# Adjacency-masked attention with normalised scores, residual add and layer norm

A Trainium2 kernel in raw Bass, and a series of changes to it. Each change is traced through the code, then its result is given.

The kernel is a set of engine programs under one `nc.Block()`, ordered against one another by semaphores. At the start the tensor engine multiplies `wq` by `wk` into banks 4 to 7; each operand is split into a `hi` part copied by the scalar engine and a `lo` remainder from a subtraction, so three matmuls stand for one product. Each batch then runs `y_products`, `s_products` and `v_products`, block products of seven rounds whose sums the vector, scalar and gpsimd engines put together. The scores are masked by the adjacency and their squares summed into a norm, `outputs` multiplies them by the values, and the vector engine adds the residual and normalises the rows. On the sync, scalar and vector engines the first and last batches are unrolled around a `Fori`, and per-batch waits add a multiple of the batch number.

## The inputs

The reference program's inputs, by name, type and shape:

~~~text
x: float32 [16, 1024, 512]
adj: float32 [1024, 1024]
L0_gnn_Wq: float32 [512, 512]
L0_gnn_Wk: float32 [512, 512]
L0_gnn_Wv: float32 [512, 512]
~~~

## The kernel

This version passes the check below. Parts that the changes do not touch are left out, as marked.

~~~python
from contextlib import ExitStack
import concourse.bass as bass
from concourse import mybir
F32 = mybir.dt.float32
BF16 = mybir.dt.bfloat16
F32R = mybir.dt.float32r
ALU = mybir.AluOpType
ACT = mybir.ActivationFunctionType
AX = mybir.AxisListType
P = 128
BANK = 512
DMA = 16
EPS = 1e-5
X11, X12, X22, S1, S2, S3, S4 = range(7)
B11, B21, B22, T1, T2, T3, T4 = range(7)
LEFT = {1: X11, 2: X12, 3: S4, 4: X22, 5: S1, 6: S2, 7: S3}
RIGHT = {1: B11, 2: B21, 3: B22, 4: T4, 5: T1, 6: T2, 7: T3}
Y_ROUNDS = (1, 5, 2, 6, 4, 7, 3)
S_ROUNDS = (1, 6, 2, 7, 5, 4, 3)
V_ROUNDS = (1, 6, 2, 7, 5, 4, 3)
X_PIECES = (X11, X22, S1, X12, S2, S3, S4)
X_SUMS = (S1, S2, S3, S4)
def adjacency_attention_layernorm(nc, x, xT, adj, wq, wk, wvT, a_kept, w_kept, out):
    B, N, D = x.shape
    KD = D // P
    MT = N // P
    HALVES = N // BANK
    Q = 32
    HT = MT // 2
    assert D == BANK and HALVES == 2 and KD == 4 and MT == 8
    Y_COUNT = 14
    S_COUNT = 28
    V_COUNT = 14
    IDLE_PRODUCTS = 11
    COPIES = (P // Q) ** 2
    SQRING = 2
    CRING = 3
    RRING = 4
    with ExitStack() as ctx:
        def sb(name, shape, dt):
            return ctx.enter_context(nc.sbuf_tensor(name, shape, dt))
        def sem(name):
            return ctx.enter_context(nc.semaphore(name))
# ... lines 44 to 62 left out
        banks = ctx.enter_context(nc.psum_tensor("banks", [P, 8, BANK], F32))
# ... lines 64 to 150 left out
        def raw_block(n, d):
            return x_raw[:, 2 * d:2 * d + 2, n * BANK:(n + 1) * BANK]
# ... lines 153 to 157 left out
        X_IN_TILE = {0: (X11, X22), 1: (S1,), 2: (X12,), 3: (S2,), 4: (S3,), 5: (S4,)}
        first_raw_of = dict(raw_of)
        first_raw_of.update({S1: rel[:, 2:4, BANK:N], S2: rel[:, HT:HT + 2, 0:BANK]})
        def c11(i):
            return rel[:, i, 0:BANK]
        def c12(i):
            return rel[:, i, BANK:N]
        def c21(i):
            return rel[:, HT + i, 0:BANK]
        def c22(i):
            return rel[:, HT + i, BANK:N]
# ... lines 169 to 171 left out
        def adj_of(m, half):
            return scr[:, adj_slot[m], half * BANK:(half + 1) * BANK]
# ... lines 174 to 181 left out
        def v_block(whole, m_half, e_half, i):
            first = HT * m_half + 2 * i
            return whole[:, first:first + 2, e_half * 2 * P:(e_half + 1) * 2 * P]
        V_BLOCKS = ((0, 0), (1, 1), (1, 0), (0, 1))
        def pair_of(ap):
            return ap.rearrange("p (m e) -> p m e", m=2)
        def y_count(b, k, j):
            return b * Y_COUNT + (2 * Y_ROUNDS.index(k) + j + 1)
        def s_count(b, k, i):
            return b * S_COUNT + (14 * (i // 2) + 2 * S_ROUNDS.index(k) + i % 2 + 1)
        def v_count(b, k, i):
            return b * V_COUNT + (2 * V_ROUNDS.index(k) + i + 1)
        square_order = []
        for pair in range(2):
            for block_name in ("m11", "m22", "m21", "m12"):
                square_order += [(block_name, 2 * pair), (block_name, 2 * pair + 1)]
        block_of = {"m11": c11, "m12": c12, "m21": c21, "m22": c22}
        masked_sem = {"m11": s_m11, "m12": s_m12, "m21": s_m21, "m22": s_m22}
        half_of = {"m11": 0, "m21": 0, "m12": 1, "m22": 1}
        firsts = {("m11", 0), ("m22", 0)}
        added_order = [s for s in square_order if s not in firsts]
        ADDED = len(added_order)
        SQUARES = len(square_order)
# ... lines 205 to 208 left out
        w_stage = rel[:, :, :].rearrange("p m (a n) -> p (m a) n", n=BANK)
        wq_raw, wk_raw, a_sums = (w_stage[:, KD * i:KD * (i + 1), :] for i in (0, 2, 3))
        def staged(first):
            return yv[:, first * BANK:(first + KD) * BANK].rearrange("p (i n) -> p i n", n=BANK)
        wq_hi, wq_lo, wk_hi, wk_lo = (staged(first) for first in (0, 8, 12, 22))
        wv_raw = res
        def wv_block(d, e):
            return wv_raw[:, 2 * d:2 * d + 2, e * 2 * P:(e + 1) * 2 * P]
        def wv_sum_block(i):
            return v_raw[:, i, :].rearrange("p (d e) -> p d e", d=2)
        wv_raw_of = {B11: wv_block(0, 0), B21: wv_block(1, 0), B22: wv_block(1, 1),
                     T1: wv_sum_block(0), T2: wv_sum_block(1), T3: wv_sum_block(2), T4: wv_sum_block(3)}
        WV_PIECES = (B11, B21, B22, T1, T3, T2, T4)
        WV_SUMS = (T1, T3, T2, T4)
        def w_v(w):
            return w.rearrange("(k p) d -> p k d", p=P)
        zeros = w_stage[:, KD, :].bitcast(BF16)
        A_BANK = 4
        def a_block(d, e):
            return banks[:, A_BANK + 2 * d:A_BANK + 2 * d + 2, e * 2 * P:(e + 1) * 2 * P]
        def a_sum_block(i):
            return a_sums[:, i, :].rearrange("p (d e) -> p d e", d=2)
        a12_raw = wk_raw[:, 1, :].rearrange("p (d e) -> p d e", d=2)
        a_raw_of = {B11: a_block(0, 0), B21: a_block(1, 0), B22: a_block(1, 1),
                    T1: a_sum_block(0), T2: a_sum_block(1), T3: a_sum_block(2), T4: a_sum_block(3)}
        A_PIECES = (B11, T1, B21, T2, T4, B22)
        A_SUMS = (T1, T3, T2, T4)
        A_HI = (B11, T1, B21, B22, T2, T3, T4)
        a_place = {q: i + 1 for i, q in enumerate(A_PIECES)}
        a_hi_place = {q: i + 1 for i, q in enumerate(A_HI)}
        a_sum_place = {q: i + 1 for i, q in enumerate(A_SUMS)}
        def cols(i):
            return slice(i * P, (i + 1) * P)
        block = ctx.enter_context(nc.Block())
        @block.sync
        def _(sp):
            def load_adj(m):
                sp.dma_start(scr[:, adj_slot[m], :], adj_v[:, m, :]).then_inc(adj_loaded[m], DMA)
            def load_x(b, halves=(1, 0)):
                for n in halves:
                    rows = slice(n * BANK, (n + 1) * BANK)
                    sp.dma_start(x_raw[:, :, rows], xT_v[b, :, :, rows]).then_inc(x_loaded[n], DMA)
            def load_res(b, t):
                sp.dma_start(res[:, t % RRING, :], x_v[b, :, t, :]).then_inc(res_loaded[t % RRING], DMA)
            for k in range(KD):
                sp.dma_start(wq_raw[:, k, :], w_v(wq)[:, k, :]).then_inc(wqk_loaded[k], DMA)
                sp.dma_start(wk_raw[:, k, :], w_v(wk)[:, k, :]).then_inc(wqk_loaded[k], DMA)
# ... lines 256 to 260 left out
            def store(b, t):
                sp.wait_ge(normed, b * MT + (t + 1))
                sp.dma_start(out_v[b, :, t, :], res[:, t % RRING, :]).then_inc(out_stored[t % RRING], DMA)
            def wait_stored(b, t):
                sp.wait_ge(out_stored[t % RRING], b * (2 * DMA) + (t // RRING + 1) * DMA)
            def batch(b, first, last):
# ... lines 267 to 300 left out
                        if t - 1 < RRING:
                            load_res(b, t - 1 + RRING)
                        elif not last:
                            load_res(b + 1, t - 1 - RRING)
                wait_stored(b, MT - 1)
                if not last:
                    load_res(b + 1, MT - 1 - RRING)
            batch(0, True, False)
            with sp.Fori(1, B - 1) as b:
                batch(b, False, False)
            batch(B - 1, False, True)
        @block.tensor
        def _(pe):
            def product(bank_ap, pairs, first, ready=None):
                on = not first
                for i, ((l_hi, l_lo), (r_hi, r_lo)) in enumerate(pairs):
                    if ready:
                        pe.wait_ge(*ready[i])
                    pe.matmul(bank_ap, l_hi, r_hi, start=first and i == 0, stop=False, skip_group_check=on)
                    pe.matmul(bank_ap, l_hi, r_lo, start=False, stop=False, skip_group_check=on)
                    mm = pe.matmul(bank_ap, l_lo, r_hi, start=False, stop=i == len(pairs) - 1, skip_group_check=on)
                return mm
            pe.wait_ge(zeros_set, 1)
            for i in range(IDLE_PRODUCTS):
                pe.matmul(bank[0], zeros[:, 0:P], zeros[:, 0:BANK], start=True, stop=True)
            for ks, js in (((0, 1), range(KD)), ((2, 3), (0, 1)), ((2, 3), (2, 3))):
                for k in ks:
                    pe.wait_ge(w_hi_made, 2 * k + 2)
                    for j in js:
                        pe.matmul(bank[A_BANK + j], wq_hi[:, k, cols(j)], wk_hi[:, k, :], start=(k == 0), stop=False,
                                  skip_group_check=True)
                    pe.wait_ge(w_split, 2 * k + 1)
                    for j in js:
                        pe.matmul(bank[A_BANK + j], wq_lo[:, k, cols(j)], wk_hi[:, k, :], start=False, stop=False,
                                  skip_group_check=True)
                    pe.wait_ge(w_split, 2 * k + 2)
                    for j in js:
                        mm = pe.matmul(bank[A_BANK + j], wq_hi[:, k, cols(j)], wk_lo[:, k, :], start=False,
                                       stop=(k == KD - 1), skip_group_check=True)
                        if k == KD - 1:
                            mm.then_inc(a_done, 1)
            def y_products(b):
                pe.wait_ge(a_loaded, b * DMA + DMA)
                for k in Y_ROUNDS:
                    left, right = LEFT[k], RIGHT[k]
                    pe.wait_ge(x_split, b * 7 + x_place[left])
                    if right == T3:
                        pe.wait_ge(a_t3_split, 1)
                    else:
                        pe.wait_ge(a_split, a_place[right])
                    if k == 6:
                        pe.wait_ge(a_sum, a_sum_place[T3])
                    for j in range(2):
                        if k == 1:
                            pe.wait_ge(o_taken, b * MT + (0 + j + 1))
                        if k == 5:
                            pe.wait_ge(o_taken, b * MT + (2 + j + 1))
                        if k == 6:
                            pe.wait_ge(o_taken, b * MT + (4 + j + 1))
                        if k == 2:
                            pe.wait_ge(y_p1, b * 2 + (j + 1))
                        if k == 4:
                            pe.wait_ge(y_w, b * 2 + (j + 1))
                        if k == 7:
                            pe.wait_ge(y_q, b * 2 + (j + 1))
                        if k == 3:
                            pe.wait_ge(y_c11, b * 2 + (j + 1))
                            pe.wait_ge(y_split[B11], b * 2 + (j + 1))
                        product(y_bank[y_into[k]][j],
                                [((a_hi[:, right, d, cols(j)], a_lo[:, right, d, cols(j)]),
                                  (x_hi[:, left, d, :], x_lo[:, left, d, :])) for d in range(2)],
                                k in (1, 5, 6, 3)).then_inc(y_done, 1)
            def s_products(b, pair):
                for k in S_ROUNDS:
                    left, right = LEFT[k], RIGHT[k]
                    if pair == 0:
                        pe.wait_ge(y_split[right], b * 2 + 2)
                    for i in (2 * pair, 2 * pair + 1):
                        j = i % 2
                        if k == 1 and pair == 0:
                            pe.wait_ge(o_taken, b * MT + (6 + j + 1))
                        if k == 1 and pair == 1:
                            pe.wait_ge(y_c22, b * 2 + (j + 1))
                        if k == 6 and pair == 0:
                            pe.wait_ge(y_c12, b * 2 + (j + 1))
                        if k == 6 and pair == 1:
                            pe.wait_ge(s_m11, b * HT + (j + 1))
                        if k == 5 and pair == 0:
                            pe.wait_ge(y_split[T3], b * 2 + (j + 1))
                        if k == 5 and pair == 1:
                            pe.wait_ge(s_c21, b * HT + (j + 1))
                        if k == 2:
# ... lines 393 to 397 left out
                        if k == 3:
                            pe.wait_ge(s_c22, b * HT + (i + 1))
                        product(s_bank[pair][s_into[k]][j],
                                [((x_hi[:, left, d, cols(i)], x_lo[:, left, d, cols(i)]),
                                  (y_hi[:, right, d, :], y_lo[:, right, d, :])) for d in range(2)],
                                k in (1, 6, 5)).then_inc(s_done, 1)
            def v_products(b):
                pe.wait_ge(w_loaded, b * DMA + DMA)
                for k in V_ROUNDS:
                    left, right = LEFT[k], RIGHT[k]
                    for i in range(2):
# ... lines 409 to 420 left out
                        if k == 3:
                            pe.wait_ge(v_c22, b * 2 + (i + 1))
                        into = pair_of(v_bank[s_into[k]][i])
                        for h in range(2):
                            rows = cols(2 * i + h)
                            mm = product(into[:, h, :],
                                         [((x_hi[:, left, d, rows], x_lo[:, left, d, rows]),
                                           (wv_hi[:, right, d, :], wv_lo[:, right, d, :])) for d in range(2)],
                                         k in (1, 6, 5) and h == 0)
                        mm.then_inc(v_done, 1)
            def outputs(b):
                v_order = (4, 5, 6, 7, 0, 1, 2, 3)
                for t in range(MT):
# ... lines 434 to 438 left out
                    if t == 0:
                        ready = [(v_split, b * MT + (5 + n // 2)) for n in range(MT)]
                    product(bank[t],
                            [((chunk_hi[c][:, m, :], chunk_lo[c][:, m, :]), (v_hi[:, m, :], v_lo[:, m, :]))
                             for m in v_order], True, ready).then_inc(o_done, 1)
            def batch(b):
                y_products(b)
                s_products(b, 0)
                s_products(b, 1)
                v_products(b)
                outputs(b)
# ... lines 450 to 452 left out
        def _(act):
            def x_piece(b, q, first=False):
                if q == X22:
                    act.wait_ge(x_loaded[1], b * DMA + DMA)
                elif q in (X11, X12):
                    act.wait_ge(x_loaded[0], b * DMA + DMA)
                elif first:
                    act.wait_ge(first_sum[q], 1)
                else:
                    act.wait_ge(x_sum, b * 4 + x_sum_place[q])
                raw = first_raw_of[q] if first else raw_of[q]
                act.activation(x_hi[:, q, :, :], raw, ACT.Copy).then_inc(x_hi_made, 1)
            for k in range(KD):
                act.wait_ge(wqk_loaded[k], 2 * DMA)
                act.activation(wq_hi[:, k, :], wq_raw[:, k, :], ACT.Copy).then_inc(w_hi_made, 1)
                act.activation(wk_hi[:, k, :], wk_raw[:, k, :], ACT.Copy).then_inc(w_hi_made, 1)
            def wv_hi_piece(i):
                q = WV_PIECES[i]
                if q in WV_SUMS:
                    act.wait_ge(wv_sum, WV_SUMS.index(q) + 1)
                else:
                    act.wait_ge(wv_loaded, 2 * DMA)
                act.wait_ge(a_stored, DMA)
                act.wait_ge(y_done, Y_COUNT)
                act.activation(wv_hi[:, q, :, :], wv_raw_of[q], ACT.Copy).then_inc(wv_hi_made, 1)
            def a_hi_piece(q):
                if q in A_SUMS:
                    act.wait_ge(a_sum, a_sum_place[q])
                else:
                    act.wait_ge(a_done, 2 if q == B11 else KD)
                act.activation(a_hi[:, q, :, :], a_raw_of[q], ACT.Copy).then_inc(a_hi_made, 1)
            x_piece(0, X11, True)
            a_hi_piece(B11)
            act.activation(a12_raw, a_block(0, 1), ACT.Copy).then_inc(a12_copied, 1)
            x_piece(0, X22, True)
            a_hi_piece(T1)
            x_piece(0, S1, True)
            x_piece(0, X12, True)
            for q in (B21, B22):
                a_hi_piece(q)
            def y_hi_piece(b, q, j, source):
                act.activation(y_hi[:, q, j, :], source, ACT.Copy).then_inc(y_hi_made[q], 1)
            def y_first(b):
                for j in range(2):
                    act.wait_ge(y_done, y_count(b, 1, j))
                    act.activation(y_p1_raw[j], y_bank["a"][j], ACT.Copy).then_inc(y_p1, 1)
            def y_blocks(b, first):
                for j in range(2):
                    act.wait_ge(y_done, y_count(b, 2, j))
                    act.activation(y_c11_raw[j], y_bank["a"][j], ACT.Copy).then_inc(y_c11, 1)
                    y_hi_piece(b, B11, j, y_bank["a"][j])
                if first:
                    a_hi_piece(T4)
                    x_piece(b, S3, True)
                    x_piece(b, S4, True)
                for j in range(2):
                    act.wait_ge(y_done, y_count(b, 4, j))
                    y_hi_piece(b, T3, j, y_bank["b"][j])
                for j in range(2):
                    act.wait_ge(y_t2, b * 2 + (j + 1))
                    y_hi_piece(b, T2, j, y_t2_raw[j])
                for j in range(2):
                    act.wait_ge(y_c22, b * 2 + (j + 1))
                    y_hi_piece(b, B22, j, y_b22_raw[j])
                for j in range(2):
                    act.wait_ge(y_c12, b * 2 + (j + 1))
                    y_hi_piece(b, B21, j, y_b21_raw[j])
            def y_t1_block(b, j):
                act.wait_ge(y_t1, b * 2 + (j + 1))
                y_hi_piece(b, T1, j, y_t1_raw[j])
            def y_last_block(b):
                for j in range(2):
                    act.wait_ge(y_t4, b * 2 + (j + 1))
                    y_hi_piece(b, T4, j, y_t4_raw[j])
            def s_copy(b, i):
                act.wait_ge(s_done, s_count(b, 1, i))
                act.activation(c21(i), s_bank[i // 2]["a"][i % 2], ACT.Copy).then_inc(s_p1, 1)
            def square(b, name, i):
                act.wait_ge(masked_sem[name], b * HT + (i + 1))
                if (name, i) in firsts:
                    act.wait_ge(blocks_turned, b * HALVES + (half_of[name] + 1))
                    target = square_sum[:, half_of[name], :]
                else:
                    n = added_order.index((name, i))
                    act.wait_ge(square_added, b * ADDED + (n + 1))
                    target = squares[:, n % SQRING, :]
                act.activation(target, block_of[name](i), ACT.Square).then_inc(squared, 1)
            def chunk(b, t):
                if t < CRING:
                    act.wait_ge(s_done, b * S_COUNT + S_COUNT)
                    for masked in (s_m11, s_m22, s_m21, s_m12):
                        act.wait_ge(masked, b * HT + HT)
                else:
                    act.wait_ge(o_done, b * MT + (t - CRING + 1))
                act.activation(chunk_hi[t % CRING], rel[:, :, cols(t)], ACT.Copy).then_inc(chunk_hi_made, 1)
            def place_quads(b, half):
                act.wait_ge(blocks_summed, b + 1)
                for to in (2 * half, 2 * half + 1):
                    for of in range(P // Q):
                        act.activation(quad_sums[Q * to:Q * (to + 1), :, of], block_sums[Q * of:Q * (of + 1), to::P // Q],
                                       ACT.Copy).then_inc(quads_placed, 1)
            def v_copy(b, i):
                act.wait_ge(v_done, v_count(b, 1, i))
                act.activation(v_p1_raw[i], v_bank["a"][i], ACT.Copy).then_inc(v_p1, 1)
            def v_hi_piece(b, block, i):
                if block == (0, 0):
                    act.wait_ge(v_done, v_count(b, 2, i))
                    source = v_bank["a"][i]
                if block == (1, 1):
                    act.wait_ge(v_c22, b * 2 + (i + 1))
                    source = v_c22_raw[i]
                if block == (1, 0):
                    act.wait_ge(v_c21, b * 2 + (i + 1))
                    source = v_p1_raw[i]
                if block == (0, 1):
                    act.wait_ge(v_c12, b * 2 + (i + 1))
                    source = v_u2_raw[i]
                act.activation(v_block(v_hi, *block, i), pair_of(source), ACT.Copy).then_inc(v_hi_made, 1)
            def batch(b, first, last):
                if not first:
                    y_first(b)
                y_blocks(b, first)
                s_copy(b, 0)
                y_t1_block(b, 0)
                s_copy(b, 1)
                y_t1_block(b, 1)
                y_last_block(b)
                for name, i in square_order[0:2]:
                    square(b, name, i)
                if first:
                    for i in range(7):
                        wv_hi_piece(i)
                for name, i in square_order[2:6]:
                    square(b, name, i)
                s_copy(b, 2)
                s_copy(b, 3)
                for name, i in square_order[6:SQUARES - 1]:
                    square(b, name, i)
                v_copy(b, 0)
                square(b, *square_order[SQUARES - 1])
                v_copy(b, 1)
                chunk(b, 0)
                v_hi_piece(b, (0, 0), 0)
                chunk(b, 1)
                v_hi_piece(b, (0, 0), 1)
                chunk(b, 2)
                place_quads(b, 0)
                for i in range(2):
                    v_hi_piece(b, (1, 1), i)
                place_quads(b, 1)
                for block in V_BLOCKS[2:]:
                    for i in range(2):
                        v_hi_piece(b, block, i)
                if not last:
                    for q in X_IN_TILE[0]:
# ... lines 608 to 614 left out
            y_first(0)
            x_piece(0, S2, True)
            for q in (T2, T3):
                a_hi_piece(q)
            batch(0, True, False)
            with act.Fori(1, B - 1) as b:
                batch(b, False, False)
            batch(B - 1, False, True)
        @block.vector
        def _(dve):
            def x_piece(b, q, first=False):
                raw = first_raw_of[q] if first else raw_of[q]
                dve.wait_ge(x_hi_made, b * 7 + x_place[q])
                dve.tensor_tensor(x_lo[:, q, :, :], raw, x_hi[:, q, :, :].bitcast(F32),
                                  ALU.subtract).then_inc(x_split, 1)
            for k in range(KD):
                dve.wait_ge(w_hi_made, 2 * k + 1)
                dve.tensor_tensor(wq_lo[:, k, :], wq_raw[:, k, :], wq_hi[:, k, :].bitcast(F32),
                                  ALU.subtract).then_inc(w_split, 1)
                dve.wait_ge(w_hi_made, 2 * k + 2)
                dve.tensor_tensor(wk_lo[:, k, :], wk_raw[:, k, :], wk_hi[:, k, :].bitcast(F32),
                                  ALU.subtract).then_inc(w_split, 1)
            def a_sum_of(q):
                if q == T1:
                    dve.wait_ge(a12_copied, 1)
                    dve.tensor_tensor(a_raw_of[T1], a12_raw, a_block(0, 0), ALU.subtract).then_inc(a_sum, 1)
                if q == T3:
                    dve.wait_ge(a_hi_made, a_hi_place[B22])
                    dve.tensor_tensor(a_raw_of[T3], a_block(1, 1), a12_raw, ALU.subtract).then_inc(a_sum, 1)
                if q == T2:
                    dve.wait_ge(a_sum, a_sum_place[T1])
                    dve.tensor_tensor(a_raw_of[T2], a_block(1, 1), a_raw_of[T1], ALU.subtract).then_inc(a_sum, 1)
                if q == T4:
                    dve.wait_ge(a_sum, a_sum_place[T2])
                    dve.tensor_tensor(a_raw_of[T4], a_raw_of[T2], a_block(1, 0), ALU.subtract).then_inc(a_sum, 1)
            def a_lo_piece(q):
                dve.wait_ge(a_hi_made, a_hi_place[q])
                if q == B11:
                    dve.wait_ge(a12_copied, 1)
                if q == B21:
                    dve.wait_ge(a_hi_made, a_hi_place[B22])
                dve.tensor_tensor(a_lo[:, q, :, :], a_raw_of[q], a_hi[:, q, :, :].bitcast(F32),
                                  ALU.subtract).then_inc(a_split, 1)
            x_piece(0, X11, True)
            a_lo_piece(B11)
            a_sum_of(T1)
            x_piece(0, X22, True)
            a_lo_piece(T1)
            x_piece(0, S1, True)
            x_piece(0, X12, True)
            a_lo_piece(B21)
            a_sum_of(T3)
            a_sum_of(T2)
            x_piece(0, S2, True)
            a_lo_piece(T2)
            def wv_sum_of(q):
                if q == T1:
                    dve.wait_ge(wv_loaded, 2 * DMA)
                    dve.tensor_tensor(wv_raw_of[T1], wv_block(0, 1), wv_block(0, 0), ALU.subtract).then_inc(wv_sum, 1)
                if q == T3:
                    dve.tensor_tensor(wv_raw_of[T3], wv_block(1, 1), wv_block(0, 1), ALU.subtract).then_inc(wv_sum, 1)
                if q == T2:
                    dve.wait_ge(wv_sum, 1)
                    dve.tensor_tensor(wv_raw_of[T2], wv_block(1, 1), wv_raw_of[T1], ALU.subtract).then_inc(wv_sum, 1)
                if q == T4:
                    dve.wait_ge(wv_sum, 3)
                    dve.tensor_tensor(wv_raw_of[T4], wv_block(1, 0), wv_raw_of[T2], ALU.subtract).then_inc(wv_sum, 1)
            def wv_lo_piece(i):
                q = WV_PIECES[i]
                dve.wait_ge(wv_hi_made, i + 1)
                lo = dve.tensor_tensor(wv_lo[:, q, :, :], wv_raw_of[q], wv_hi[:, q, :, :].bitcast(F32), ALU.subtract)
                if i == 6:
                    lo.then_inc(w_loaded, DMA)
            def y_lo_piece(b, q, j, source):
                dve.wait_ge(y_hi_made[q], b * 2 + (j + 1))
                dve.tensor_tensor(y_lo[:, q, j, :], source, y_hi[:, q, j, :].bitcast(F32),
                                  ALU.subtract).then_inc(y_split[q], 1)
            def y_first(b):
                bb = y_bank["b"]
                for j in range(2):
                    dve.wait_ge(y_p1, b * 2 + (j + 1))
                    dve.wait_ge(y_done, y_count(b, 5, j))
                    dve.tensor_tensor(y_b22_raw[j], bb[j], y_p1_raw[j], ALU.add).then_inc(y_w, 1)
            def y_blocks(b, first):
# ... lines 699 to 706 left out
                if first:
                    x_piece(b, S3, True)
                    for j in range(2):
                        y_lo_piece(b, B11, j, a[j])
                    x_piece(b, S4, True)
                    a_lo_piece(B22)
                    dve.wait_ge(a_split, len(A_PIECES))
                    dve.wait_ge(a_t3_split, 1)
                for j in range(2):
                    dve.wait_ge(y_c11, b * 2 + (j + 1))
                    dve.wait_ge(y_hi_made[T3], b * 2 + (j + 1))
                    dve.tensor_tensor(y_t2_raw[j], bb[j], y_c11_raw[j], ALU.add).then_inc(y_t2, 1)
                    y_lo_piece(b, T3, j, bb[j])
                for j in range(2):
                    y_lo_piece(b, T2, j, y_t2_raw[j])
# ... lines 722 to 730 left out
            def s_blocks(b, pair, first):
                a, bb, c = (s_bank[pair][n] for n in ("a", "b", "c"))
                tiles = (2 * pair, 2 * pair + 1)
                for i in tiles:
                    dve.wait_ge(s_p1, b * HT + (i + 1))
                    dve.wait_ge(s_done, s_count(b, 6, i))
                    dve.tensor_tensor(c12(i), c[i % 2], c21(i), ALU.add).then_inc(s_u2, 1)
                if first and pair == 0:
                    for q in WV_SUMS:
                        wv_sum_of(q)
                if pair == 0:
                    for j in range(2):
                        y_lo_piece(b, B22, j, y_b22_raw[j])
                for i in tiles:
                    dve.wait_ge(adj_loaded[i], b * DMA + DMA)
                    dve.wait_ge(s_done, s_count(b, 2, i))
                    dve.tensor_tensor(c11(i), a[i % 2], adj_of(i, 0), ALU.mult).then_inc(s_m11, 1)
                for i in tiles:
                    if pair == 0:
                        dve.wait_ge(y_t1, b * 2 + (i + 1))
                        dve.wait_ge(y_split[B22], b * 2 + (i + 1))
                    dve.wait_ge(s_done, s_count(b, 7, i))
                    dve.tensor_tensor(c22(i), c[i % 2], c21(i), ALU.add).then_inc(s_r, 1)
                for i in tiles:
                    dve.wait_ge(s_r, b * HT + (i + 1))
                    dve.wait_ge(s_done, s_count(b, 5, i))
                    dve.tensor_tensor(c22(i), bb[i % 2], c22(i), ALU.add).then_inc(s_c22, 1)
                if first and pair == 0:
                    wv_lo_piece(0)
                    wv_lo_piece(1)
                for i in tiles:
                    dve.wait_ge(s_done, s_count(b, 4, i))
                    dve.tensor_tensor(c21(i), c[i % 2], c21(i), ALU.add).then_inc(s_c21, 1)
                if first and pair == 0:
                    wv_lo_piece(2)
                    wv_lo_piece(3)
                for i in tiles:
                    dve.wait_ge(adj_loaded[HT + i], b * DMA + DMA)
                    dve.wait_ge(s_c21, b * HT + (i + 1))
                    dve.tensor_tensor(c21(i), c21(i), adj_of(HT + i, 0), ALU.mult).then_inc(s_m21, 1)
                for i in tiles:
                    dve.wait_ge(s_u2, b * HT + (i + 1))
                    dve.wait_ge(s_done, s_count(b, 3, i))
                    dve.tensor_tensor(c12(i), bb[i % 2], c12(i), ALU.add).then_inc(s_c12, 1)
                if first and pair == 0:
                    for n in (4, 5, 6):
                        wv_lo_piece(n)
                for i in tiles:
                    dve.wait_ge(s_c12, b * HT + (i + 1))
                    dve.tensor_tensor(c12(i), c12(i), adj_of(i, 1), ALU.mult).then_inc(s_m12, 1)
            def v_lo_piece(b, block, i, source):
                dve.wait_ge(v_hi_made, b * 8 + (2 * V_BLOCKS.index(block) + i + 1))
                dve.tensor_tensor(v_block(v_lo, *block, i), pair_of(source), v_block(v_hi, *block, i).bitcast(F32),
                                  ALU.subtract).then_inc(v_split, 1)
            def v_sum(b, k, i):
                a, bb, c = (v_bank[n][i] for n in ("a", "b", "c"))
                if k == 6:
                    dve.wait_ge(v_p1, b * 2 + (i + 1))
                    dve.wait_ge(v_done, v_count(b, 6, i))
                    dve.tensor_tensor(v_u2_raw[i], c, v_p1_raw[i], ALU.add).then_inc(v_u2, 1)
                if k == 7:
                    dve.wait_ge(blocks_turned, b * HALVES + (HALVES + HALVES))
                    dve.wait_ge(v_done, v_count(b, 7, i))
# ... lines 794 to 805 left out
            def chunk(b, t):
                dve.wait_ge(chunk_hi_made, b * MT + (t + 1))
                dve.tensor_tensor(chunk_lo[t % CRING], rel[:, :, cols(t)], chunk_hi[t % CRING].bitcast(F32),
                                  ALU.subtract).then_inc(chunk_split, 1)
            def turn_squares(b):
                dve.wait_ge(square_added, b * ADDED + (ADDED + SQRING))
                for h in range(HALVES):
                    dve.transpose(squares[:, h, :], square_sum[:, h, :]).then_inc(blocks_turned, 1)
            def sum_squares(b):
                dve.wait_ge(blocks_turned, b * HALVES + (HALVES + HALVES))
                dve.tensor_reduce(block_sums[:, :], squares[:, :, :].rearrange("p h (c q) -> p (h c) q", q=Q),
                                  AX.X, ALU.add).then_inc(blocks_summed, 1)
            def norms(b):
                dve.wait_ge(quads_placed, b * COPIES + COPIES)
                dve.tensor_reduce(norm2[:, :], quad_sums[:, :, :], AX.X, ALU.add).then_inc(norm2_made, 1)
            def output(b, t):
# ... lines 822 to 824 left out
                dve.wait_ge(o_done, b * MT + (t + 1))
                dve.scalar_tensor_tensor(out=res[:, slot, :], in0=bank[t], scalar=rnorm[:, t:t + 1],
                                         in1=res[:, slot, :], op0=ALU.mult, op1=ALU.add).then_inc(o_taken, 1)
                dve.wait_ge(o_taken, b * MT + (t + 1 + MT))
# ... lines 829 to 833 left out
            def normalise(b, t):
                slot = t % RRING
                dve.wait_ge(rstd_made, b * MT + (t + 1))
                dve.tensor_scalar(res[:, slot, :], res[:, slot, :], mean_var[:, 0:1], rstd[:, 0:1],
                                  ALU.subtract, ALU.mult).then_inc(normed, 1)
            def batch(b, first, last):
# ... lines 840 to 868 left out
                for t in range(MT):
                    if t == 0 and not last:
                        for q in X_IN_TILE[0]:
                            x_piece(b + 1, q)
# ... lines 873 to 881 left out
            a_lo_piece(T4)
            batch(0, True, False)
            with dve.Fori(1, B - 1) as b:
                batch(b, False, False)
            batch(B - 1, False, True)
        @block.gpsimd
        def _(pool):
            pool.memset(w_stage[:, KD, :], 0.0).then_inc(zeros_set, 1)
            pool.memset(minus_half[:, :], -0.5).then_inc(const_set, 1)
            pool.sem_inc(o_taken, MT)
# ... lines 892 to 915 left out
            pool.tensor_tensor(first_raw_of[S2], first_raw_of[S1], raw_of[X11],
                               ALU.subtract).then_inc(first_sum[S2], 1)
            pool.wait_ge(a_hi_made, a_hi_place[T3])
            pool.tensor_tensor(a_lo[:, T3, :, :], a_raw_of[T3], a_hi[:, T3, :, :].bitcast(F32),
                               ALU.subtract).then_inc(a_t3_split, 1)
# ... lines 921 to 924 left out
            def t1_raw(b, j):
                pool.wait_ge(y_t2, b * 2 + (j + 1))
                pool.wait_ge(y_c22, b * 2 + (j + 1))
                pool.tensor_tensor(y_t1_raw[j], y_b22_raw[j], y_t2_raw[j], ALU.subtract).then_inc(y_t1, 1)
            def t4_raw(b, j):
                pool.wait_ge(y_c12, b * 2 + (j + 1))
                pool.tensor_tensor(y_t4_raw[j], y_b21_raw[j], y_t2_raw[j], ALU.subtract).then_inc(y_t4, 1)
            def y_lo_piece(b, q, j, source):
                pool.wait_ge(y_hi_made[q], b * 2 + (j + 1))
                pool.tensor_tensor(y_lo[:, q, j, :], source, y_hi[:, q, j, :].bitcast(F32),
                                   ALU.subtract).then_inc(y_split[q], 1)
            def y_blocks(b):
                t1_raw(b, 0)
                t1_raw(b, 1)
                y_lo_piece(b, T1, 0, y_t1_raw[0])
                t4_raw(b, 0)
                y_lo_piece(b, T1, 1, y_t1_raw[1])
                t4_raw(b, 1)
                y_lo_piece(b, T4, 0, y_t4_raw[0])
                y_lo_piece(b, T4, 1, y_t4_raw[1])
            def mask22(b, i):
                pool.wait_ge(adj_loaded[HT + i], b * DMA + DMA)
                pool.wait_ge(s_c22, b * HT + (i + 1))
                pool.tensor_tensor(c22(i), c22(i), adj_of(HT + i, 1), ALU.mult).then_inc(s_m22, 1)
            def add_square(b, name, i):
                n = added_order.index((name, i))
                h = half_of[name]
                pool.wait_ge(squared, b * SQUARES + (square_order.index((name, i)) + 1))
                pool.wait_ge(square_added, b * ADDED + (n + SQRING))
                pool.tensor_tensor(square_sum[:, h, :], square_sum[:, h, :], squares[:, n % SQRING, :],
                                   ALU.add).then_inc(square_added, 1)
            def s_blocks(b):
                for name, i in square_order:
                    if name == "m22" and i % 2 == 0:
                        mask22(b, i)
                        mask22(b, i + 1)
                    if (name, i) not in firsts:
                        add_square(b, name, i)
            def power_norm(b):
                pool.wait_ge(norm2_made, b + 1)
                pool.tensor_tensor(rnorm[:, :], norm2[:, :], minus_half[:, :], ALU.pow).then_inc(rnorm_made, 1)
            def power_var(b, t):
                pool.wait_ge(var_made, b * MT + (t + 1))
                pool.tensor_tensor(rstd[:, :], var_eps[:, :], minus_half[:, 0:1], ALU.pow).then_inc(rstd_made, 1)
            def batch(b, last):
                y_blocks(b)
                s_blocks(b)
                power_norm(b)
                sums = {} if last else {-1: (S1,), 0: (S2,), 1: (S3,), 2: (S4,)}
                for q in sums.get(-1, ()):
                    x_sum_of(b + 1, q)
                for t in range(MT):
                    power_var(b, t)
                    for q in sums.get(t, ()):
                        x_sum_of(b + 1, q)
# ... lines 980 to 982 left out
def kernel(x, adj, L0_gnn_Wq, L0_gnn_Wk, L0_gnn_Wv):
# ... lines 984 to 996 left out
    args = [nc.dram_tensor(name, a.shape, mybir.dt.from_np(a.dtype), kind="ExternalInput").ap()
            for name, a in arrays.items()]
    a_kept = nc.dram_tensor("a_kept", (P, 14 * BANK), F32).ap()
    w_kept = nc.dram_tensor("w_kept", (P, 14 * BANK), F32).ap()
    out = nc.dram_tensor("out", x.shape, mybir.dt.from_np(x.dtype), kind="ExternalOutput").ap()
# ... lines 1002 to 1005 left out
~~~

## The check

Each version is built for the chip and then run in the instruction-level simulator with its race detector on. The run must end, and the outputs must be finite and agree with the reference within bounds. A version can fail by a data race (a PSUM bank conflict among them), a semaphore race, a deadlock, NaN or inf, wrong values, a read of memory that it has not written, or a refusal by the build. The simulator fills memory that was never written with NaN and refuses most reads of bytes that still belong to an earlier tile.

## Change 1, to the kernel above

~~~diff
--- before.py
+++ after.py
@@ -325,18 +325,13 @@
                 pe.matmul(bank[0], zeros[:, 0:P], zeros[:, 0:BANK], start=True, stop=True)
             for ks, js in (((0, 1), range(KD)), ((2, 3), (0, 1)), ((2, 3), (2, 3))):
                 for k in ks:
-                    pe.wait_ge(w_hi_made, 2 * k + 2)
-                    for j in js:
-                        pe.matmul(bank[A_BANK + j], wq_hi[:, k, cols(j)], wk_hi[:, k, :], start=(k == 0), stop=False,
-                                  skip_group_check=True)
-                    pe.wait_ge(w_split, 2 * k + 1)
-                    for j in js:
-                        pe.matmul(bank[A_BANK + j], wq_lo[:, k, cols(j)], wk_hi[:, k, :], start=False, stop=False,
-                                  skip_group_check=True)
                     pe.wait_ge(w_split, 2 * k + 2)
                     for j in js:
-                        mm = pe.matmul(bank[A_BANK + j], wq_hi[:, k, cols(j)], wk_lo[:, k, :], start=False,
-                                       stop=(k == KD - 1), skip_group_check=True)
+                        l_hi, l_lo = wq_hi[:, k, cols(j)], wq_lo[:, k, cols(j)]
+                        into = bank[A_BANK + j]
+                        pe.matmul(into, l_hi, wk_hi[:, k, :], start=(k == 0), stop=False)
+                        pe.matmul(into, l_hi, wk_lo[:, k, :], start=False, stop=False)
+                        mm = pe.matmul(into, l_lo, wk_hi[:, k, :], start=False, stop=(k == KD - 1))
                         if k == KD - 1:
                             mm.then_inc(a_done, 1)
             def y_products(b):
@@ -503,6 +498,7 @@
                     y_hi_piece(b, B11, j, y_bank["a"][j])
                 if first:
                     a_hi_piece(T4)
+                    a_hi_piece(T3)
                     x_piece(b, S3, True)
                     x_piece(b, S4, True)
                 for j in range(2):
@@ -577,7 +573,7 @@
                 s_copy(b, 1)
                 y_t1_block(b, 1)
                 y_last_block(b)
-                for name, i in square_order[0:2]:
+                for name, i in square_order[0:4]:
                     square(b, name, i)
                 if first:
                     for i in range(7):
~~~

The change gives the weight product one `w_split` wait per `k` and three matmuls in a row per bank without `skip_group_check`, adds an `a_hi_piece(T3)` call in `y_blocks`, and widens the first slice of squares to `square_order[0:4]`. Two things are to be checked: whether each write of `a_hi` at `T3` is ordered against its readers, and whether `squared` and `square_sum` receive each square exactly once per batch.

`A_HI` gives `T3` place 6. The scalar engine first writes that piece in `for q in (T2, T3):`, ahead of `batch(0, True, False)`. After `pool.wait_ge(a_hi_made, a_hi_place[T3])` gpsimd reads `a_hi[:, T3, :, :]` and raises `a_t3_split`. The added call writes the piece again, and `a_hi_piece` waits only on `a_sum` at 2, met before the first write.

The last gpsimd step the scalar queue has waited for is `first_sum[S2]`, issued before that read. `y_done` at 6 covers round 2, while the tensor engine asks for `a_t3_split` only in round 7. The second write is therefore unordered against the gpsimd read: a data race. It repeats the same values, yet the race detector refuses the overlap.

`square_order` has 16 entries; the slices now issue 4 + 4 + 9 + 1 = 18, entries 2 and 3 twice. The repeat of `("m22", 0)` releases the add of `("m21", 0)`, waiting for 5, too early. That second fault is met later, since `y_blocks` precedes the squares on the scalar queue.

Verdict: it fails with a data race.

Result: the version failed with a data race.

~~~text
RaceCondition: Single-core race (core 0)
WRITE(aw) without proper synchronization with prior op READ(aw) which is Pool instruction #10, but this WRITE is only synchronized with Pool instructions through #9.
Prior Instruction I-3019 :  PL TensorTensor wait:S[a_hi_made]>=6 out=[dt.float32r@aw_set+6144:[[7168, 128], [1, 512]]] in=[dt.float32@rel_set+7168:[[8192, 128], [1, 512]], dt.float32@aw_set+2560:[[7168, 128], [1, 512]]] op=AluOpType.subtract  update:S[a_t3_split]++1
Current Instruction I-1210 : ACT Activation wait:S[a_sum]>=2 out=[dt.float32r@aw_set+2560:[[7168, 128], [1, 512]]] in=[dt.float32@rel_set+7168:[[8192, 128], [1, 512]], 0, 1, 0] func=ActivationFunctionType.Copy  update:S[a_hi_made]++1
~~~

## Change 2, to the kernel above

~~~diff
--- before.py
+++ after.py
@@ -325,18 +325,13 @@
                 pe.matmul(bank[0], zeros[:, 0:P], zeros[:, 0:BANK], start=True, stop=True)
             for ks, js in (((0, 1), range(KD)), ((2, 3), (0, 1)), ((2, 3), (2, 3))):
                 for k in ks:
-                    pe.wait_ge(w_hi_made, 2 * k + 2)
-                    for j in js:
-                        pe.matmul(bank[A_BANK + j], wq_hi[:, k, cols(j)], wk_hi[:, k, :], start=(k == 0), stop=False,
-                                  skip_group_check=True)
-                    pe.wait_ge(w_split, 2 * k + 1)
-                    for j in js:
-                        pe.matmul(bank[A_BANK + j], wq_lo[:, k, cols(j)], wk_hi[:, k, :], start=False, stop=False,
-                                  skip_group_check=True)
                     pe.wait_ge(w_split, 2 * k + 2)
                     for j in js:
-                        mm = pe.matmul(bank[A_BANK + j], wq_hi[:, k, cols(j)], wk_lo[:, k, :], start=False,
-                                       stop=(k == KD - 1), skip_group_check=True)
+                        l_hi, l_lo = wq_hi[:, k, cols(j)], wq_lo[:, k, cols(j)]
+                        into = bank[A_BANK + j]
+                        pe.matmul(into, l_hi, wk_hi[:, k, :], start=(k == 0), stop=False)
+                        pe.matmul(into, l_hi, wk_lo[:, k, :], start=False, stop=False)
+                        mm = pe.matmul(into, l_lo, wk_hi[:, k, :], start=False, stop=(k == KD - 1))
                         if k == KD - 1:
                             mm.then_inc(a_done, 1)
             def y_products(b):
~~~

The change replaces three staged waits per `k` in the weight product by one wait on `w_split`, issues three matmuls per bank together, and drops `skip_group_check`. Two things are to be checked: whether `w_split` at `2 * k + 2` covers all four operands of that `k`, and whether each bank from `A_BANK` holds a single accumulation group from its `start` to its `stop`.

For each `k` the scalar engine raises `w_hi_made` to `2 * k + 1` after `wq_hi[:, k, :]` and to `2 * k + 2` after `wk_hi[:, k, :]`. The vector engine waits for the first count, writes `wq_lo[:, k, :]`, waits for the second, writes `wk_lo[:, k, :]`, and raises `w_split` once per write. The Trainium skill's page "PSUM — Partial Sum Buffer" calls both queues strict FIFO. A `w_split` of 8 at `k = 3` thus stands behind a `w_hi_made` of 8, and all four operands are written before the three matmuls read them.

Bank `A_BANK + j` takes four values of `k` times three matmuls, 12 in all. `start=(k == 0)` falls on the first and `stop=(k == KD - 1)` on the twelfth. The four groups overlap in time, but each fills its own bank of 512 fp32, and that page limits the clearing by a first matmul to one 2 KiB bank. The idle products use `bank[0]`. `a_done` reaches 2 once banks 4 and 5 are complete, the count `a_hi_piece(B11)` needs, and `KD` after all four.

Verdict: it passes the check.

Result: the version passed the check.

## Change 3, to the kernel above

~~~diff
--- before.py
+++ after.py
@@ -349,7 +349,7 @@
                     else:
                         pe.wait_ge(a_split, a_place[right])
                     if k == 6:
-                        pe.wait_ge(a_sum, a_sum_place[T3])
+                        pe.wait_ge(a_sum, a_sum_place[T1])
                     for j in range(2):
                         if k == 1:
                             pe.wait_ge(o_taken, b * MT + (0 + j + 1))
~~~

The change makes the tensor engine's extra wait before the round `k == 6` of `y_products` ask `a_sum` for the place of `T1` instead of `T3`. Two things are to be checked: whether all reads of the `a_block` data in the banks of `y_bank[y_into[6]]` have ended before that round writes them, and whether the `a_split` wait for `T2` covers the round's `a_hi` and `a_lo` operands.

Round 6 waits on `o_taken` for output tiles 4 and 5, whose banks 4 and 5 hold `a_block(0, 0)` and `a_block(0, 1)`. Their readers are `a_hi_piece(B11)` and the `a12_raw` copy on the scalar engine, and `a_lo_piece(B11)` and `a_sum_of(T1)` on the vector engine, which waits for `a_hi_made` at 1 and for `a12_copied`. `T3`, place 2 in `A_SUMS`, takes `a_block(1, 1)` from banks 6 and 7. The line in front, `pe.wait_ge(a_split, a_place[right])`, asks for 4. The vector queue, strict FIFO by the Trainium skill's page "PSUM — Partial Sum Buffer", reaches its fourth `a_lo_piece` behind all those reads, so both banks are free.

`RIGHT[6]` is `T2`, fourth in `A_PIECES` and fifth in `A_HI`. `a_lo_piece(T2)` waits for `a_hi_made` at 5, writes `a_lo`, and raises `a_split` to 4. The fifth `a_hi` piece itself waited for `a_sum` at 3. An `a_split` of 4 therefore means both operands are written and `a_sum` has passed 2 as well as 1, so the smaller count gives up no ordering.

Verdict: it passes the check.

Result: the version passed the check.
